# A change to a kernel

A Trainium2 kernel in raw Bass. Each change is traced through the code before it is run; then its result is given, and at the end why.

## The inputs

From the reference program:

~~~python
kernel_name = 'mk_cond_resid_d4_seqx_r8_c07b4d'
~~~

The reference program's inputs, by name, type and shape:

~~~text
x: float32 [32, 32, 256]
itok_B_1_198: int32 [32]
itok_B_0_6: int32 [32]
itok_Bx257_0_4111: int32 [32, 257]
itok_B_37_3939: int32 [32]
itok_B_0_15: int32 [32]
L0_cond_weights: float32 [200, 32, 32]
L1_cond_W: float32 [256, 256]
L1_cond_A: float32 [8, 16, 256]
L1_cond_Bm: float32 [8, 256, 16]
L1_cond_scalings: float32 [8]
L2_cond_Wq: float32 [256, 256]
L2_cond_Wk: float32 [128, 256]
L2_cond_Wv: float32 [128, 256]
L2_cond_Wo: float32 [256, 256]
L2_cond_q_norm_scale: float32 [32]
L2_cond_k_norm_scale: float32 [32]
L2_cond_k_blocks: float32 [4112, 4, 16, 32]
L2_cond_v_blocks: float32 [4112, 4, 16, 32]
L3_cond_W: float32 [16, 256, 256]
L3_cond_b: float32 [16, 256]
~~~

## The kernel

This version passes the check below. Parts that the changes do not touch are left out, as marked.

~~~python
from contextlib import ExitStack
import numpy as np
import concourse.bass as bass
from concourse import mybir
from concourse.alu_op_type import AluOpType as ALU
ACT = mybir.ActivationFunctionType
AX = mybir.AxisListType
F32 = mybir.dt.float32
BF16 = mybir.dt.bfloat16
I32 = mybir.dt.int32
P = 128
B, T, D = 32, 32, 256
KC = D // P
B4 = P // T
NT = B // B4
H, G, HD = 8, 4, 32
GS = H // G
KV = G * HD
BLOCK, WINDOW, NBLK = 16, 128, 257
SLOTS = 257
NPOOL = 16 * NBLK
SCALE = float(D) ** -0.5
EPS = 1e-6
THETA = 10000.0
ADAPTERS, RANK = 8, 16
EXPERTS = 16
WB = 11
KEYS = WB * BLOCK
KB = KEYS - P
BP, BT_ = P // BLOCK, WB - P // BLOCK
NU = 3
SEQS = (11, 11, 10)
PU = tuple(s * WB for s in SEQS)
UCOL = (0, PU[0], PU[0] + PU[1])
FLAT = B * WB
UNIT_OF = [b // SEQS[0] for b in range(B)]
NW = 3
NWI = B * NW
ROWS = NWI * BLOCK
NONE = 2000
PAIRS = B // 2
NE = 16
BIG = 1e30
TWO_PI_HI = 6.28125
TWO_PI_MID = 0.0019350051879882812
TWO_PI_LO = 2 * np.pi - TWO_PI_HI - TWO_PI_MID
ROUND = 12582912.0
PI_SAFE = 3.1415925
EARLY = ("unit_seq", "unit_blk", "unit_row", "wr_seq", "wr_blk", "wr_row", "in_tile", "quad", "inv")
# ... lines 50 to 88 left out
def program(nc, x, cond, adapter_idx, table, kv_lens, expert_ids, W0, W1, A1, B1, s1, Wq, Wk, Wv, Wo, q_norm, k_norm,
# ... lines 90 to 92 left out
    def sb(name, shape, dt=F32):
        return ctx.enter_context(nc.sbuf_tensor(name, shape, dt))
    def sem(name):
        return ctx.enter_context(nc.semaphore(name))
    with ctx:
        wr_rows = nc.dram_tensor("wr_rows", [ROWS, 2 * KV], F32).ap()
        wr_blocks = wr_rows.rearrange("(p o) c -> p (o c)", o=BLOCK)
        v_rows = nc.dram_tensor("v_rows", [NU, P * BLOCK, KV], F32).ap()
        cst = sb("cst", [P, cols.width])
        def C(name, parts=P, a=0, b=None):
            lo, hi = cols.at[name]
            return cst[0:parts, lo + a:(hi if b is None else lo + b)]
        ident = C("ident")
        ones = sb("ones", [P, P])
        eps = sb("eps", [P, 1])
        warm = sb("warm", [P, 2])
        natQ = sb("natQ", [P, 2 * 4 * D])
        nat = natQ[:, :].rearrange("p (c m d) -> p c m d", c=2, m=4)
        QT = natQ[:, :].rearrange("p (n b c) -> p n b c", n=NT, b=B4)
        natA = sb("natA", [P, D])
        natB = sb("natB", [P, KC, P])
        AT = sb("AT", [P, KC, P])
        BT = sb("BT", [P, D])
        WoT = sb("WoT", [P, GS, D])
        BKV = natA
# ... lines 118 to 124 left out
        xin_m = sb("xin_m", [P, NT * D])
# ... lines 126 to 130 left out
        kvn_m = sb("kvn_m", [P, NT * 2 * KV])
        kvn = kvn_m[:, :].rearrange("p (n c) -> p n c", n=NT)
        mixg = kvn_m[0:B, 0:T * T]
        S = kvn_m[:, 0:2 * 4 * KEYS].rearrange("p (i u j r) -> p i u j r", i=2, u=2, j=2)
# ... lines 135 to 139 left out
        PTA = x1_m[:, 0:2 * 4 * P].rearrange("p (i j u r) -> p i j u r", i=2, j=2, u=2)
        PTB = x1_m[:, 2 * 4 * P:2 * 4 * P + 2 * 2 * P].rearrange("p (i u r) -> p i u r", i=2, u=2)
# ... lines 142 to 145 left out
        qn_m = sb("qn_m", [P, NT * D])
        qn = qn_m[:, :].rearrange("p (n c) -> p n c", n=NT)
# ... lines 148 to 157 left out
        CH = BLOCK * 2 * KV
# ... lines 159 to 164 left out
        vm_m = sb("vm_m", [P, B * P])
        vt_m = sb("vt_m", [P, B * P])
        KT = kt_m[:, :].rearrange("p (b r) -> p b r", b=B)
        Vm = vm_m[:, :].rearrange("p (b c) -> p b c", b=B)
        Vt = vt_m[:, :].rearrange("p (b i c) -> p b i c", b=PAIRS, i=2)
        RAW = BLOCK * KV
        mask_m = sb("mask_m", [P, B * KEYS // 2])
        mask = mask_m[:, :].bitcast(BF16).rearrange("p (b r) -> p b r", b=B)
        raw = {(NU, 0): kvn_m[:, :], (NU, 1): mask_m[:, 0:RAW], (0, 0): vm_m[:, 0:RAW], (0, 1): vm_m[:, RAW:2 * RAW],
               (1, 0): kt_m[:, 0:RAW], (1, 1): kt_m[:, RAW:2 * RAW], (2, 0): xin_m[:, 0:RAW], (2, 1): vt_m[:, 0:RAW]}
        MB = 8
        dist = [t[:, 0:MB * KEYS].rearrange("p (b r) -> p b r", b=MB)
                for t in (xin_m, kvn_m, vm_m, vm_m[:, RAW:2 * RAW])]
        lens_i = sb("lens_i", [P, B], I32)
        cond_i = sb("cond_i", [B, 1], I32)
        adp_i = sb("adp_i", [P, B], I32)
# ... lines 181 to 207 left out
        mid = sb("mid", [P, B])
# ... lines 209 to 217 left out
        bank = [ctx.enter_context(nc.psum_tensor(f"bank{i}", [P, 512], F32)) for i in range(8)]
# ... lines 219 to 228 left out
        s_perm = {i: sem(f"blocks_permuted{i[0]}{i[1]}") for i in raw}
        s_base, s_new, s_patch = sem("writer_blocks_written"), sem("new_rows_written"), [sem(f"patched{u}") for u in range(NU)]
# ... lines 231 to 233 left out
        s_kvT, s_kvTk, s_aT, s_aTk, s_cmp, s_cmpk, s_qT, s_qTk, s_w1i, s_w1T, s_w1Tk, s_wop, s_woT, s_woTk = (sem(n) for n in (
            "kv_weights_turned", "kv_weights_kept", "lora_turned", "lora_kept", "composed", "composed_kept", "q_weights_turned",
            "q_weights_kept", "identity_added", "w1_turned", "w1_kept", "wo_permuted", "wo_turned", "wo_kept"))
        s_l0, s_x1A = sem("mix_done"), sem("x1_kept")
        s_xa, s_xas, s_l1, s_x2 = sem("down_done"), sem("down_kept"), sem("layer1_done"), sem("x2_kept")
# ... lines 239 to 242 left out
        s_kss, s_krt, s_qss, s_qrt, s_nstep, s_kready, s_qready = (sem(n) for n in (
            "k_sums_ready", "k_roots_ready", "q_sums_ready", "q_roots_ready", "norm_step", "k_ready", "q_ready"))
        s_mid, s_dist, s_dsq, s_mask = (sem(n) for n in ("middles_ready", "distances_ready", "distances_squared", "masks_ready"))
        s_vz = sem("v_tails_zeroed")
        s_vo, s_v = [sem(f"values_out{u}") for u in range(NU)], [sem(f"values_back{u}") for u in range(NU)]
        s_kt, s_ktk = sem("k_turned"), sem("k_turned_kept")
        s_qtr, s_qt = sem("q_turned"), sem("q_turned_kept")
# ... lines 250 to 261 left out
        def permutation(i):
            u, kv = i
            n = P if u < NU else NWI
            dst = blkp[u] if u < NU else blkw
            return dst[0:n, :].rearrange("p (o k g d) -> p k g o d", o=BLOCK, k=2, g=G)[:, kv, :, :, :], \
                raw[i][0:n, :].rearrange("p (g o d) -> p g o d", g=G, o=BLOCK)
        MIX_DVE, MIX_ACT = ((0, 0), (0, 1), (0, 2), (1, 0), (1, 1)), ((0, 3), (1, 2), (1, 3))
        KT_BANK = (3, 4, 0, 7)
        Q_BANK = (1, 2, 1, 2)
        QT_BANK, QT_STEP = (5, 6, 0, 7), {0: 2, 2: 3}
        L1_BANK = (5, 6)
        TURN, PV, PROJECT, LAYER3 = 1, 2, 4, 4
        KEEP_O, KEEP_X3, RESULT = 4, 5, 6
# ... lines 275 to 280 left out
        def _(sp):
            sp.dma_start(cond_i[:, :], cond.unsqueeze(1)).then_inc(s_cond, 16)
            sp.dma_start(lens_i[:, :], kv_lens.partition_broadcast(P)).then_inc(s_lens, 16)
            sp.dma_start(cst[:, 0:cols.early], consts[:, 0:cols.early]).then_inc(s_cst0, 16)
# ... lines 285 to 293 left out
            sp.dma_start(adp_i[:, :], adapter_idx.partition_broadcast(P)).then_inc(s_adp, 16)
            sp.dma_start(scal[:, :], s1.unsqueeze(1).broadcast_to([ADAPTERS, RANK])).then_inc(s_adp, 16)
            sp.dma_start(ids_i[:, :], expert_ids.partition_broadcast(P)).then_inc(s_ids, 16)
            for j, w in enumerate((q_norm, k_norm)):
# ... lines 298 to 300 left out
            for kv in range(2):
                sp.wait_ge(s_perm[NU, kv], 1)
            sp.dma_start(wr_blocks, blkw[0:NWI, :]).then_inc(s_base, 16)
            sp.wait_ge(s_ids, 16)
            def expert(b):
                if b < NE:
                    if b % 8 == 0:
                        u = (0, 2)[b // 8]
                        sp.wait_ge(s_kt, 4 * (u + 1))
                        sp.wait_ge(s_vo[u], 16)
                else:
                    sp.wait_ge(s_l3, (b - NE) // B4 + 1)
                e = sp.value_load(ids_i[0:1, b:b + 1], min_val=0, max_val=EXPERTS - 1)
                sp.dma_start(We(b), W3[bass.ds(e, 1), :, :].rearrange("e (c p) o -> p (e c) o", p=P)) \
                    .then_inc(s_we[b % NE // B4], 16)
            def values_out(u):
                sp.wait_ge(s_patch[u], 16)
                sp.dma_start(v_rows[u].rearrange("(p o) c -> p o c", o=BLOCK), by_o[u][:, :, 1, :]).then_inc(s_vo[u], 16)
# ... lines 319 to 355 left out
        def _(pool):
            ptt = pool.tensor_tensor
            steps = [0]
            def link(ins):
                steps[0] += 1
                ins.then_inc(s_ps, 1)
                pool.wait_ge(s_ps, steps[0])
# ... lines 363 to 369 left out
            def of_tokens(dst, src, add):
                link(ptt(sel8[:, :, :], src.rearrange("p (n b) -> p n b", b=B4), C("quad").unsqueeze(1).broadcast_to([P, NT, B4]), ALU.mult))
                link(ptt(sel8[:, :, 0:2], sel8[:, :, 0:2], sel8[:, :, 2:4], ALU.add))
                link(ptt(dst[:, :].unsqueeze(2), sel8[:, :, 0:1], sel8[:, :, 1:2], ALU.add))
                if add is not None:
                    link(ptt(dst[:, :], dst[:, :], add.broadcast_to([P, NT]), ALU.add))
# ... lines 376 to 378 left out
            ptt(ang[:, :, 0, :], pos[:, :].unsqueeze(2).broadcast_to([P, NT, HD // 2]),
                C("inv").unsqueeze(1).broadcast_to([P, NT, HD // 2]), ALU.mult).then_inc(s_an, 1)
            pool.wait_ge(s_tidx, 1)
            table_1 = table.rearrange("b s -> (b s)").unsqueeze(1)
# ... lines 383 to 386 left out
            def load_blocks(i):
                u, kv = i
                n = P
                pool.wait_ge(s_tab[u], 16)
                pool.indirect_dma_start(out=raw[i][0:n, :], out_offset=None, in_=(pool_k, pool_v)[kv],
                                        in_offset=bass.IndirectOffsetOnAxis(ap=tab_i[0:n, u:u + 1], axis=0)).then_inc(s_raw[i], 16)
# ... lines 393 to 396 left out
            load_blocks((2, 0))
            pool.wait_ge(s_vz, 1)
            load_blocks((2, 1))
            pool.wait_ge(s_wo_l, 16)
            for oc in range(KC):
                pool.tensor_copy(wo_s[:, oc, :].rearrange("p (s g d) -> p g s d", s=GS, g=G),
                                 nat[:, oc, 3, :].rearrange("p (g s d) -> p g s d", g=G, s=GS)).then_inc(s_wop, 1)
            pool.wait_ge(s_idf, 1)
            of_tokens(eid, idf[:, :], None)
            pool.sem_inc(s_eid, 1)
            pool.wait_ge(s_rowi, B4)
            pool.wait_ge(s_base, 16)
            for n in range(NT):
                if n % 4 == 0:
                    pool.wait_ge(s_kready, n // 4 + 1)
                    pool.wait_ge(s_vk, n // 4 + 1)
                pool.indirect_dma_start(out=wr_rows, out_offset=bass.IndirectOffsetOnAxis(ap=row_i[:, n:n + 1], axis=0),
                                        in_=kvn[:, n, :], in_offset=None, bounds_check=ROWS - 1, oob_is_err=False).then_inc(s_new, 16)
            pool.wait_ge(s_new, 16 * NT)
            pool.wait_ge(s_pidx, 1)
            for u in range(NU):
                for kv in range(2):
                    pool.wait_ge(s_perm[u, kv], 1)
                pool.indirect_dma_start(out=blkp[u][:, :], out_offset=None, in_=wr_blocks,
                                        in_offset=bass.IndirectOffsetOnAxis(ap=patch_i[:, u:u + 1], axis=0),
                                        bounds_check=NWI - 1, oob_is_err=False).then_inc(s_patch[u], 16)
            pool.wait_ge(s_mid, 1)
            pool.wait_ge(s_perm[2, 0], 1)
            for c in range(B // MB):
                ptt(dist[c], C("iota").unsqueeze(1).broadcast_to([P, MB, KEYS]),
                    mid[:, MB * c:MB * c + MB].unsqueeze(2).broadcast_to([P, MB, KEYS]), ALU.add).then_inc(s_dist, 1)
            pool.wait_ge(s_eidi, 1)
            def bias(n):
                if n == 0:
                    pool.wait_ge(s_kt, 8)
                    pool.wait_ge(s_vo[1], 16)
                pool.indirect_dma_start(out=be[:, n, :], out_offset=None, in_=b3,
                                        in_offset=bass.IndirectOffsetOnAxis(ap=eid_i[:, n:n + 1], axis=0)).then_inc(s_be[n // 4], 16)
            for p in range(PAIRS):
                pool.wait_ge(s_ri, p + 1)
                e_ = pr[:, p % 2, :, :].rearrange("p u r -> p (u r)").rearrange("p (i r) -> p i r", i=4)
                pool.tensor_tensor(e_, e_, ri[:, p % 2, :].unsqueeze(2).broadcast_to([P, 4, KEYS]),
                                   ALU.mult).then_inc(s_pn, 1)
                if p in (2, 3):
                    bias(2 * p - 4)
# ... lines 442 to 445 left out
        def _(act):
# ... lines 447 to 451 left out
            act.wait_ge(s_kvT, 1)
            act.copy(WkvT, square(0)).then_inc(s_kvTk, 1)
            act.wait_ge(s_mixz, 1)
            act.wait_ge(s_mixt, 1)
            for h, q in MIX_ACT:
                dst, src = mix_part(h, q)
                act.copy(dst, src).then_inc(s_mixA, 1)
            act.wait_ge(s_w1T, 1)
            act.copy(W1T, square(0)).then_inc(s_w1Tk, 1)
            act.wait_ge(s_aT, 1)
            act.copy(AT[:, :, :], bank[3][:, 0:D].rearrange("p (c o) -> p c o", c=KC)).then_inc(s_aTk, 1)
            act.copy(BT[:, :], bank[3][:, D:2 * D]).then_inc(s_aTk, 1)
            act.wait_ge(s_cmp, 1)
            act.copy(WkvT, square(1)).then_inc(s_cmpk, 1)
            act.copy(BKV[:, :], bank[2][:, 0:D]).then_inc(s_cmpk, 1)
            def keep_x1(h):
                for c in range(KC):
                    act.wait_ge(s_l0, 2 * h + c + 1)
                    act.copy(x1T[:, c, 512 * h:512 * h + 512], bank[(5, 6, 4, 3)[2 * h + c]][:, :]).then_inc(s_x1A, 1)
            def permute(i):
                dst, src = permutation(i)
                act.wait_ge(s_raw[i], 16)
                act.copy(dst, src).then_inc(s_perm[i], 1)
            def keep_k(i):
                act.wait_ge(s_kp, i + 1)
                b_ = bank[1 + i][:, :].rearrange("p (t c) -> p t c", t=4)
                if i == 0:
                    act.wait_ge(s_perm[NU, 0], 1)
                act.activation(ksq[:, 4 * i:4 * i + 4, :], b_, ACT.Square).then_inc(s_kk, 1)
                act.copy(kvn[:, 4 * i:4 * i + 4, 0:KV], b_).then_inc(s_kk, 1)
            def keep_v(i):
                act.wait_ge(s_vp, i + 1)
                act.copy(kvn[:, 4 * i:4 * i + 4, KV:2 * KV], bank[3 + i][:, :].rearrange("p (t c) -> p t c", t=4)).then_inc(s_vk, 1)
            def root_k(h):
                act.wait_ge(s_kss, h + 1)
                act.activation(rstdk[:, 4 * h:4 * h + 4, :], ssk[:, 4 * h:4 * h + 4, :], ACT.Sqrt,
                               bias=eps[:, 0:1], scale=1.0 / HD).then_inc(s_krt, 1)
            def keep_qn(t):
                act.wait_ge(s_qp, t + 1)
                if t == 0:
                    act.wait_ge(s_woT, 1)
                b_ = bank[Q_BANK[t]][:, :].rearrange("p (j c) -> p j c", j=2)
                act.copy(qn[:, 2 * t:2 * t + 2, :], b_).then_inc(s_qk, 1)
                if t >= 2:
                    act.wait_ge(s_qss, t - 1)
                else:
                    act.wait_ge(s_kss, 2)
                    act.wait_ge(s_kready, 2)
                act.activation(q_sq(t).rearrange("p n h e -> p n (h e)"), b_, ACT.Square).then_inc(s_qk, 1)
            def root_q(h):
                act.wait_ge(s_qss, h + 1)
                act.activation(rstd[:, 2 * h:2 * h + 2, :], ssq[:, 2 * h:2 * h + 2, :], ACT.Sqrt,
                               bias=eps[:, 0:1], scale=1.0 / HD).then_inc(s_qrt, 1)
            def keep_qt(i):
                act.wait_ge(s_qtr, i + 1)
                for j in range(2):
                    act.copy(QT[:, 2 * i + j, :, :].rearrange("p b (s t) -> p s b t", s=GS),
                             bank[QT_BANK[i]][:, j * D:j * D + D].rearrange("p (s b t) -> p s b t", s=GS, b=B4)).then_inc(s_qt, 1)
            def keep_x2(k):
                act.wait_ge(s_l1, k + 1)
                act.copy(x2T[:, k % 2, 512 * (k // 2):512 * (k // 2) + 512], bank[L1_BANK[k % 2]][:, :]).then_inc(s_x2, 1)
            def keep_kt(c):
                u = c // 4
                act.wait_ge(s_kt, c + 1)
                dst = kt_m[:, SEQS[0] * u * KEYS:SEQS[0] * u * KEYS + PU[u] * BLOCK].rearrange("p (j o) -> p j o", o=BLOCK)
                act.copy(dst[:, :, 4 * (c % 4):4 * (c % 4) + 4],
                         bank[KT_BANK[c % 4]][:, :].rearrange("p (o j) -> p j o", o=4)[:, 0:PU[u], :]).then_inc(s_ktk, 1)
            keep_x1(0)
            keep_x1(1)
            act.wait_ge(s_qT, 1)
            for kc in range(KC):
                act.copy(WqT[:, kc, :, :].rearrange("p s (g d) -> p s g d", g=G),
                         bank[7][:, kc * D:(kc + 1) * D].rearrange("p (g s d) -> p s g d", g=G, s=GS)).then_inc(s_qTk, 1)
            act.wait_ge(s_ar, 1)
            act.activation(trig[:, :, :, :], ang[:, :, :, :], ACT.Sin).then_inc(s_tr, 1)
            act.activation(warm[:, 0:1], eps[:, 0:1], ACT.Sqrt)
            act.wait_ge(s_ids, 16)
            act.copy(idf[:, :], ids_i[:, :]).then_inc(s_idf, 1)
            def square_dist(c):
                act.wait_ge(s_dist, c + 1)
                act.activation(dist[c], dist[c], ACT.Square).then_inc(s_dsq, 1)
            keep_k(0)
            root_k(0)
# ... lines 535 to 541 left out
            permute((1, 1))
            act.wait_ge(s_woT, 1)
            act.copy(WoT[:, :, :], square(0)).then_inc(s_woTk, 1)
            keep_x2(0)
            keep_x2(1)
            keep_qn(0)
            root_q(0)
            keep_qn(1)
            root_q(1)
            keep_x2(2)
            keep_x2(3)
            act.wait_ge(s_perm[2, 1], 1)
            act.activation(vt_m[:, 0:RAW], ones[:, 0:1].broadcast_to([P, RAW]), ACT.Copy, scale=0.0).then_inc(s_vz, 1)
            keep_qn(2)
            root_q(2)
            for c in range(4):
                if c == 0:
                    act.wait_ge(s_perm[1, 0], 1)
                    act.wait_ge(s_perm[1, 1], 1)
                keep_kt(c)
            keep_qt(0)
            keep_qn(3)
            square_dist(0)
            root_q(3)
            square_dist(1)
            act.activation(warm[:, 1:2], eps[:, 0:1], ACT.Exp)
            for c in range(4, 8):
                keep_kt(c)
            square_dist(2)
            for c in range(8, 12):
                keep_kt(c)
            square_dist(3)
            keep_qt(1)
            for n in range(PAIRS + TURN):
                if n < PAIRS:
                    for u in range(2):
# ... lines 578 to 582 left out
                            act.activation(pr_seq(n % 2, u, j), S[:, n % 2, u, j, :], ACT.Exp,
                                           bias=nb[:, n % 2, 2 * u + j:2 * u + j + 1], scale=-1.0,
                                           accum_out=rs[:, n % 2, 2 * u + j:2 * u + j + 1]).then_inc(s_exp, 1)
                if n in QT_STEP:
                    keep_qt(QT_STEP[n])
                p = n - TURN
                if 0 <= p < PAIRS:
                    act.wait_ge(s_pt, 2 * p + 1)
                    if p >= 2:
                        act.wait_ge(s_pv, p - 1)
                    act.copy(PTA[:, p % 2, :, :, :], bank[5 + p % 2][:, :].rearrange("p (j u r) -> p j u r", j=2, u=2)).then_inc(s_pta, 1)
                    act.wait_ge(s_pt, 2 * p + 2)
                    act.copy(PTB[:, p % 2, :, :], bank[1][:, 0:2 * P].rearrange("p (u r) -> p u r", u=2)).then_inc(s_ptb, 1)
        @block.vector
        def _(dve):
            ix = [0]
            def step(ins):
                ix[0] += 1
                ins.then_inc(s_ix, 1)
                dve.wait_ge(s_ix, ix[0])
            def side(ins):
                ix[0] += 1
                ins.then_inc(s_ix, 1)
            def settle():
                dve.wait_ge(s_ix, ix[0])
# ... lines 608 to 667 left out
            def scale_down(h):
                dve.wait_ge(s_xa, h + 1)
                if h == 0:
                    dve.wait_ge(s_am, 1)
                    dve.wait_ge(s_mix, 5)
                    dve.wait_ge(s_mixA, 3)
                tt(xaT[:, 512 * h:512 * h + 512].rearrange("p (b t) -> p b t", t=T),
                   bank[5 + h][:, :].rearrange("p (b t) -> p b t", t=T),
                   amask[:, 16 * h:16 * h + 16].unsqueeze(2).broadcast_to([P, 16, T]), ALU.mult).then_inc(s_xas, 1)
            def permute(i):
                dst, src = permutation(i)
                dve.wait_ge(s_raw[i], 16)
                if i[0] == 2:
                    dve.wait_ge(s_base, 16)
                cp(dst, src).then_inc(s_perm[i], 1)
            def rotations(j):
                for k in range(2):
                    for hf in range(2):
                        e = slice(HD // 2 * hf, HD // 2 * hf + HD // 2)
                        tt(rot[:, j, k, :, e], trig[:, :, 1 - k, :],
                           ns[:, j, k, e].unsqueeze(1).broadcast_to([P, NT, HD // 2]), ALU.mult).then_inc(s_rt, 1)
# ... lines 689 to 694 left out
            CNT = FLAT + NWI
# ... lines 696 to 704 left out
            step(stt(wr[:, 3, 0:BLOCK], C("wr_o", NWI), own[:, 1:2], wr[:, 1, 0:BLOCK], ALU.add, ALU.mult))
            tt(at_row[:, :, :], at_row[:, :, :], wr[:, 3, 0:BLOCK].unsqueeze(2).broadcast_to([NWI, BLOCK, T]), ALU.mult).then_inc(s_val, 1)
            scale_down(1)
            permute((NU, 1))
# ... lines 709 to 720 left out
            rotations(1)
            stt(mid[:, :], rlen[:, :], -1.0, C("half").broadcast_to([P, B]), ALU.mult, ALU.add).then_inc(s_mid, 1)
            nstep = [0]
            def nlink(ins):
                nstep[0] += 1
                ins.then_inc(s_nstep, 1)
                dve.wait_ge(s_nstep, nstep[0])
            def norm_rotate(j, i, n0, nt, nh, heads, sq, cosp, sinp, ss, rr, ready, rooted, kept, done):
                tiles = slice(n0, n0 + nt)
                whole = [P, nt, nh, HD]
                table_of = lambda k: rot[:, j, k, tiles, :].unsqueeze(2).broadcast_to(whole)
                e0, e1 = slice(0, HD // 2), slice(HD // 2, HD)
                def sums():
                    dve.wait_ge(kept, 2 * i + 2)
                    red(ss[:, tiles, :], sq, AX.X, ALU.add).then_inc(ready, 1)
                def rotate():
                    dve.wait_ge(rooted, i + 1)
                    nlink(dve.reciprocal(rr[:, tiles, :], rr[:, tiles, :]))
                    nlink(tt(heads, heads, rr[:, tiles, :].unsqueeze(3).broadcast_to(whole), ALU.mult))
                    nstep[0] += 1
                    tt(cosp, heads, table_of(0), ALU.mult).then_inc(s_nstep, 1)
                    nlink(tt(sinp, heads, table_of(1), ALU.mult))
                    nstep[0] += 2
                    tt(heads[:, :, :, e0], cosp[:, :, :, e0], sinp[:, :, :, e1], ALU.add).then_inc(s_nstep, 1)
                    tt(heads[:, :, :, e1], cosp[:, :, :, e1], sinp[:, :, :, e0], ALU.add).then_inc(s_nstep, 1)
                    dve.wait_ge(s_nstep, nstep[0])
                    dve.sem_inc(done, 1)
                return sums, rotate
            k_part = [norm_rotate(1, h, 4 * h, 4, G, k_heads(h), k_sq(h), k_sq(h), k_sin(h), ssk, rstdk, s_kss, s_krt, s_kk, s_kready)
                      for h in range(2)]
            q_part = [norm_rotate(0, i, 2 * i, 2, H, q_heads(i), q_sq(i), q_cos, q_sin, ssq, rstd, s_qss, s_qrt, s_qk, s_qready)
# ... lines 752 to 755 left out
                    .then_inc(s_rowi, 1)
            k_part[0][0]()
            dve.wait_ge(s_rt, 4)
            k_part[0][1]()
            k_part[1][0]()
            k_part[1][1]()
            permute((2, 0))
            permute((2, 1))
            rotations(0)
            dve.wait_ge(s_eid, 1)
            cp(eid_i[:, :], eid[:, :]).then_inc(s_eidi, 1)
            dve.wait_ge(s_rt, 8)
            def masks(c):
                dve.wait_ge(s_dsq, c + 1)
                stt(mask[:, MB * c:MB * c + MB, :], dist[c], (WINDOW / 2) ** 2, C("neg").unsqueeze(2).broadcast_to([P, MB, KEYS]),
                    ALU.is_ge, ALU.mult).then_inc(s_mask, 1)
            for i in range(4):
                q_part[i][0]()
                q_part[i][1]()
            for c in range(B // MB):
                masks(c)
            for n in range(PAIRS + RESULT):
                if n < PAIRS:
                    if n == 0:
                        dve.wait_ge(s_mask, B // MB)
                    if n >= 2:
                        dve.wait_ge(s_exp, 4 * (n - 1))
                    dve.wait_ge(s_sc, n + 1)
                    for u in range(2):
# ... lines 785 to 807 left out
                if g is not None:
                    dve.wait_ge(s_pv, 2 * g + 2)
                    if g >= 2:
                        dve.wait_ge(s_wo, g - 1)
                    cp(oT[:, g % 2, :, :, :].rearrange("p b s t -> p b (s t)"),
                       bank[0][:, 0:D].rearrange("p (b c) -> p b c", b=B4)).then_inc(s_ot, 1)
        @block.tensor
        def _(pe):
            mm, tr = pe.matmul, pe.transpose
            def turn_square(j, src, m):
                for kc in range(KC):
                    for oc in range(KC):
                        c0 = kc * D + oc * P
                        i_ = tr(bank[j][:, c0:c0 + P], src[:, oc, m, kc * P:(kc + 1) * P], ident)
                return i_
            def mix_down(h):
                pe.wait_ge(s_mix, (3, 5)[h])
                pe.wait_ge(s_mixA, (1, 3)[h])
                pe.wait_ge(s_x, 32)
                if h == 1:
                    pe.wait_ge(s_aTk, 2)
                for c in range(KC):
                    for t in range(4):
                        i_ = mm(bank[(5, 6, 4, 3)[2 * h + c]][:, t * P:(t + 1) * P], xin[:, 4 * h + t, c * P:(c + 1) * P],
                                mix[:, 4 * h + t, :], start=True, stop=True)
                    i_.then_inc(s_l0, 1)
            def down(h):
                pe.wait_ge(s_x1A, 2 * (h + 1))
                for kc in range(KC):
                    i_ = mm(bank[5 + h][:, :], AT[:, kc, :], x1T[:, kc, 512 * h:512 * h + 512], start=(kc == 0), stop=(kc == KC - 1))
                i_.then_inc(s_xa, 1)
# ... lines 839 to 852 left out
            def layer1(k):
                oc, h = k % 2, k // 2
                if k == 0:
                    pe.wait_ge(s_w1Tk, 1)
                    pe.wait_ge(s_aTk, 2)
                if k >= 2:
                    pe.wait_ge(s_x2, k - 1)
                o = bank[L1_BANK[k % 2]]
                for kc in range(KC):
                    mm(o[:, :], W1T[:, kc, oc * P:(oc + 1) * P], x1T[:, kc, 512 * h:512 * h + 512], start=(kc == 0), stop=False)
                mm(o[:, :], BT[:, oc * P:(oc + 1) * P], xaT[:, 512 * h:512 * h + 512], start=False, stop=True).then_inc(s_l1, 1)
            def project_q(i):
                pe.wait_ge(s_x2, 2 * (i // 2) + 2)
                if i < 2:
                    pe.wait_ge(s_kk, 2 * i + 2)
                else:
                    pe.wait_ge(s_qk, 2 * (i - 1))
                if i == 0:
                    pe.wait_ge(s_qTk, 2)
                for t in (2 * i, 2 * i + 1):
                    o = bank[Q_BANK[i]][:, (t % 2) * D:(t % 2) * D + D]
                    for kc in range(KC):
                        i_ = mm(o, x2T[:, kc, t * P:(t + 1) * P], WqT[:, kc, :, :].rearrange("p s c -> p (s c)"),
                                start=(kc == 0), stop=(kc == KC - 1))
                i_.then_inc(s_qp, 1)
            def turn_q(i):
                pe.wait_ge(s_qready, i + 1)
                if i < 2:
                    pe.wait_ge(s_x2, 4)
                elif i == 2:
                    pe.wait_ge(s_ktk, 11)
                else:
                    pe.wait_ge(s_ktk, 12)
                for j in range(2):
                    for c in range(GS):
                        i_ = tr(bank[QT_BANK[i]][:, j * D + c * P:j * D + c * P + P], qn[:, 2 * i + j, c * KV:(c + 1) * KV], ident)
                i_.then_inc(s_qtr, 1)
            def turn_k(c):
                u = c // 4
                if c % 4 == 0:
                    pe.wait_ge(s_patch[u], 16)
                if c >= 4:
                    pe.wait_ge(s_ktk, c - 3)
                elif c < 2:
                    pe.wait_ge(s_vk, c + 1)
                elif c == 2:
                    pe.wait_ge(s_woTk, 1)
                else:
                    pe.wait_ge(s_qTk, 2)
                for o in range(4):
                    i_ = tr(bank[KT_BANK[c % 4]][:, o * P:o * P + PU[u]], by_o[u][0:PU[u], 4 * (c % 4) + o, 0, :], ident[0:PU[u], 0:PU[u]])
                i_.then_inc(s_kt, 1)
            def scores(p):
                if p == 0:
                    pe.wait_ge(s_qk, 8)
                    pe.wait_ge(s_ktk, 10)
                for j in range(2):
                    pe.wait_ge(s_ktk, 4 * (UNIT_OF[2 * p + j] + 1))
                if p % 4 == 0:
                    pe.wait_ge(s_qt, p // 2 + 4 if p // 4 < 1 else 2 * (p // 4 + 1))
                if p:
                    pe.wait_ge(s_mx, 4 * p - 2)
                for j in range(2):
                    b = 2 * p + j
                    for u in range(2):
                        for k in range(2):
                            h = slice(HD * (2 * u + k), HD * (2 * u + k) + HD)
                            i_ = mm(bank[2 + (2 * p + u) % 3][GS * T * k:GS * T * k + GS * T, j * KEYS:(j + 1) * KEYS],
                                    QT[h, b // B4, b % B4, :], KT[h, b, :], start=True, stop=True)
                i_.then_inc(s_sc, 1)
            def turn_probs(p):
# ... lines 924 to 926 left out
                else:
                    pe.wait_ge(s_qt, 4)
                for j in range(2):
                    for u in range(2):
                        i_ = tr(bank[5 + p % 2][:, (2 * j + u) * P:(2 * j + u + 1) * P], pr_main(p % 2, u, j), ident)
                i_.then_inc(s_pt, 1)
                if p >= 1:
                    pe.wait_ge(s_ptb, p)
                for u in range(2):
                    i_ = tr(bank[1][:, u * P:(u + 1) * P], pr_tails(p % 2, u), ident)
                i_.then_inc(s_pt, 1)
            def pv(p):
                pe.wait_ge(s_pta, p + 1)
                pe.wait_ge(s_ptb, p + 1)
                if p == 0:
                    pe.wait_ge(s_qt, 6)
                if p % 2 == 0 and p:
                    pe.wait_ge(s_ot, p // 2)
                pe.wait_ge(s_v[UNIT_OF[2 * p]], 64)
                pe.wait_ge(s_v[UNIT_OF[2 * p + 1]], 64)
                for j in range(2):
                    b = 2 * p + j
                    for tail in range(2):
                        for k in range(G):
                            o = bank[0][HD * k:HD * k + HD, (b % B4) * GS * T:(b % B4 + 1) * GS * T]
                            c = slice(GS * T * (k % 2), GS * T * (k % 2) + GS * T)
                            v = slice(HD * k, HD * k + HD)
                            if not tail:
                                mm(o, Vm[:, b, v], PTA[:, p % 2, j, k // 2, c], start=True, stop=False)
                            else:
                                i_ = mm(o, Vt[:, p, j, v], PTB[:, p % 2, k // 2, c], start=False, stop=True)
                i_.then_inc(s_pv, 1)
            def project(g):
                pe.wait_ge(s_ot, g + 1)
                if g:
                    pe.wait_ge(s_res, g)
                else:
                    pe.wait_ge(s_qt, 8)
                for oc in range(KC):
                    for s in range(GS):
                        i_ = mm(bank[7][:, oc * P:(oc + 1) * P], WoT[:, s, oc * P:(oc + 1) * P], oT[:, g % 2, :, s, :],
                                start=(s == 0), stop=(s == GS - 1))
                i_.then_inc(s_wo, 1)
            def layer3(g):
                pe.wait_ge(s_x3, g + 1)
                o = bank[7][:, D:2 * D]
                for kc in range(KC):
                    mm(o[:, kc * P:(kc + 1) * P], x3T[:, g % 2, kc, :], ident, start=(kc == 0), stop=False, skip_group_check=True)
                for j in range(B4):
                    b = B4 * g + j
                    pe.wait_ge(s_we[b % NE // B4], 16 * B4 * (b // NE + 1))
                    for kc in range(KC):
                        i_ = mm(o[T * j:T * j + T, :], x3T[:, g % 2, kc, T * j:T * j + T], We(b)[:, kc, :],
                                start=False, stop=(kc == KC - 1), skip_group_check=True)
                i_.then_inc(s_l3, 1)
# ... lines 982 to 997 left out
            for oc in range(KC):
                i_ = mm(bank[2][:, 0:D], natB[:, oc, :], WkvT[:, oc, :], start=(oc == 0), stop=(oc == KC - 1))
            i_.then_inc(s_cmp, 1)
            mix_down(0)
            mix_down(1)
# ... lines 1003 to 1012 left out
            CNT = FLAT + NWI
# ... lines 1014 to 1030 left out
            project_kv(1, 1)
            pe.wait_ge(s_wop, KC)
            pe.wait_ge(s_rowi, B4)
            for s in range(GS):
                for oc in range(KC):
# ... lines 1036 to 1044 left out
            project_q(2)
            for c in range(4):
                turn_k(c)
            turn_q(0)
            project_q(3)
            for c in range(4, 12):
                turn_k(c)
            turn_q(1)
            scores(0)
            for n in range(PAIRS + LAYER3 - 1):
                if n + 1 < PAIRS:
                    scores(n + 1)
                if n in QT_STEP:
                    turn_q(QT_STEP[n])
                g = group_at(n, PROJECT)
                if g is not None:
                    project(g)
# ... lines 1062 to 1067 left out
_INS = ["x", "itok_B_1_198", "itok_B_0_6", "itok_Bx257_0_4111", "itok_B_37_3939", "itok_B_0_15", "L0_cond_weights",
# ... lines 1069 to 1071 left out
def kernel(**inputs):
# ... lines 1073 to 1076 left out
    for name in _INS:
        a = np.ascontiguousarray(inputs[name])
        arrays[f"in_{name}"] = a
        args.append(nc.dram_tensor(f"in_{name}", a.shape, mybir.dt.from_np(a.dtype), kind="ExternalInput").ap())
    c = Columns().data
    arrays["in_consts"] = c
    args.append(nc.dram_tensor("in_consts", c.shape, F32, kind="ExternalInput").ap())
    args.append(nc.dram_tensor("out", (B, T, D), F32, kind="ExternalOutput").ap())
# ... lines 1085 to 1088 left out
~~~

## The check

Each version is built for the chip and then run in the instruction-level simulator with its race detector on. The run must end, and the outputs must be finite and agree with the reference within bounds. A version can fail by a data race, a semaphore race, a deadlock, NaN or inf, wrong values, a read of memory that it has not written, or a refusal by the build. The simulator fills memory that was never written with NaN and refuses most reads of bytes that still belong to an earlier tile. The race detector takes semaphore waits and drains, with what follows from them, as order. Queue order serves between TensorE's matmuls and transposes, except in the row-tile case below; on another engine it does not order a compute instruction's write after an earlier compute instruction's read, whatever the distance. It also counts as data races, when nothing orders them, two engines on one PSUM bank and 32-partition quadrant, reads included; two matmuls from different row tiles of one tiling mode into one bank and quadrant; and two Pool instructions in which different Q7 cores both read or both write the same 16 partitions, the cores being counted from each operand's start partition. A wait on an engine's compute instruction covers its earlier compute instructions. Most reads of SBUF or PSUM bytes last written under another tensor's name are refused, padding included.

## Change 1, to the kernel above

~~~diff
--- before.py
+++ after.py
@@ -174,7 +174,7 @@
                (1, 0): kt_m[:, 0:RAW], (1, 1): kt_m[:, RAW:2 * RAW], (2, 0): xin_m[:, 0:RAW], (2, 1): vt_m[:, 0:RAW]}
         MB = 8
         dist = [t[:, 0:MB * KEYS].rearrange("p (b r) -> p b r", b=MB)
-                for t in (xin_m, kvn_m, vm_m, vm_m[:, RAW:2 * RAW])]
+                for t in (natQ, qn_m[:, KC * D:], vm_m, vm_m[:, RAW:2 * RAW])]
         lens_i = sb("lens_i", [P, B], I32)
         cond_i = sb("cond_i", [B, 1], I32)
         adp_i = sb("adp_i", [P, B], I32)
@@ -268,7 +268,8 @@
         MIX_DVE, MIX_ACT = ((0, 0), (0, 1), (0, 2), (1, 0), (1, 1)), ((0, 3), (1, 2), (1, 3))
         KT_BANK = (3, 4, 0, 7)
         Q_BANK = (1, 2, 1, 2)
-        QT_BANK, QT_STEP = (5, 6, 0, 7), {0: 2, 2: 3}
+        QT_BANK = (5, 6)
+        QT_STEP = {4: 4, 5: 5, 7: 6, 8: 7}
         L1_BANK = (5, 6)
         TURN, PV, PROJECT, LAYER3 = 1, 2, 4, 4
         KEEP_O, KEEP_X3, RESULT = 4, 5, 6
@@ -401,6 +402,15 @@
             for oc in range(KC):
                 pool.tensor_copy(wo_s[:, oc, :].rearrange("p (s g d) -> p g s d", s=GS, g=G),
                                  nat[:, oc, 3, :].rearrange("p (g s d) -> p g s d", g=G, s=GS)).then_inc(s_wop, 1)
+            def distances(c):
+                ptt(dist[c], C("iota").unsqueeze(1).broadcast_to([P, MB, KEYS]),
+                    mid[:, MB * c:MB * c + MB].unsqueeze(2).broadcast_to([P, MB, KEYS]), ALU.add).then_inc(s_dist, 1)
+            pool.wait_ge(s_mid, 1)
+            pool.wait_ge(s_wop, KC)
+            pool.wait_ge(s_qT, 1)
+            pool.wait_ge(s_cmp, 1)
+            distances(0)
+            distances(1)
             pool.wait_ge(s_idf, 1)
             of_tokens(eid, idf[:, :], None)
             pool.sem_inc(s_eid, 1)
@@ -412,6 +422,9 @@
                     pool.wait_ge(s_vk, n // 4 + 1)
                 pool.indirect_dma_start(out=wr_rows, out_offset=bass.IndirectOffsetOnAxis(ap=row_i[:, n:n + 1], axis=0),
                                         in_=kvn[:, n, :], in_offset=None, bounds_check=ROWS - 1, oob_is_err=False).then_inc(s_new, 16)
+            for kv in range(2):
+                pool.wait_ge(s_perm[0, kv], 1)
+            distances(2)
             pool.wait_ge(s_new, 16 * NT)
             pool.wait_ge(s_pidx, 1)
             for u in range(NU):
@@ -420,11 +433,7 @@
                 pool.indirect_dma_start(out=blkp[u][:, :], out_offset=None, in_=wr_blocks,
                                         in_offset=bass.IndirectOffsetOnAxis(ap=patch_i[:, u:u + 1], axis=0),
                                         bounds_check=NWI - 1, oob_is_err=False).then_inc(s_patch[u], 16)
-            pool.wait_ge(s_mid, 1)
-            pool.wait_ge(s_perm[2, 0], 1)
-            for c in range(B // MB):
-                ptt(dist[c], C("iota").unsqueeze(1).broadcast_to([P, MB, KEYS]),
-                    mid[:, MB * c:MB * c + MB].unsqueeze(2).broadcast_to([P, MB, KEYS]), ALU.add).then_inc(s_dist, 1)
+            distances(3)
             pool.wait_ge(s_eidi, 1)
             def bias(n):
                 if n == 0:
@@ -490,6 +499,8 @@
                 act.wait_ge(s_qp, t + 1)
                 if t == 0:
                     act.wait_ge(s_woT, 1)
+                elif t == 1:
+                    act.wait_ge(s_mask, 2)
                 b_ = bank[Q_BANK[t]][:, :].rearrange("p (j c) -> p j c", j=2)
                 act.copy(qn[:, 2 * t:2 * t + 2, :], b_).then_inc(s_qk, 1)
                 if t >= 2:
@@ -502,11 +513,10 @@
                 act.wait_ge(s_qss, h + 1)
                 act.activation(rstd[:, 2 * h:2 * h + 2, :], ssq[:, 2 * h:2 * h + 2, :], ACT.Sqrt,
                                bias=eps[:, 0:1], scale=1.0 / HD).then_inc(s_qrt, 1)
-            def keep_qt(i):
-                act.wait_ge(s_qtr, i + 1)
-                for j in range(2):
-                    act.copy(QT[:, 2 * i + j, :, :].rearrange("p b (s t) -> p s b t", s=GS),
-                             bank[QT_BANK[i]][:, j * D:j * D + D].rearrange("p (s b t) -> p s b t", s=GS, b=B4)).then_inc(s_qt, 1)
+            def keep_qt(t, b_):
+                act.wait_ge(s_qtr, t + 1)
+                act.copy(QT[:, t, :, :].rearrange("p b (s t) -> p s b t", s=GS),
+                         b_.rearrange("p (s b t) -> p s b t", s=GS, b=B4)).then_inc(s_qt, 1)
             def keep_x2(k):
                 act.wait_ge(s_l1, k + 1)
                 act.copy(x2T[:, k % 2, 512 * (k // 2):512 * (k // 2) + 512], bank[L1_BANK[k % 2]][:, :]).then_inc(s_x2, 1)
@@ -542,16 +552,17 @@
             permute((1, 1))
             act.wait_ge(s_woT, 1)
             act.copy(WoT[:, :, :], square(0)).then_inc(s_woTk, 1)
+            square_dist(0)
+            square_dist(1)
             keep_x2(0)
             keep_x2(1)
             keep_qn(0)
             root_q(0)
             keep_qn(1)
+            square_dist(2)
             root_q(1)
             keep_x2(2)
             keep_x2(3)
-            act.wait_ge(s_perm[2, 1], 1)
-            act.activation(vt_m[:, 0:RAW], ones[:, 0:1].broadcast_to([P, RAW]), ACT.Copy, scale=0.0).then_inc(s_vz, 1)
             keep_qn(2)
             root_q(2)
             for c in range(4):
@@ -559,19 +570,17 @@
                     act.wait_ge(s_perm[1, 0], 1)
                     act.wait_ge(s_perm[1, 1], 1)
                 keep_kt(c)
-            keep_qt(0)
+            act.wait_ge(s_mask, 1)
+            for t in range(2):
+                keep_qt(t, bank[QT_BANK[0]][:, t * D:t * D + D])
             keep_qn(3)
-            square_dist(0)
+            square_dist(3)
             root_q(3)
-            square_dist(1)
             act.activation(warm[:, 1:2], eps[:, 0:1], ACT.Exp)
-            for c in range(4, 8):
+            for c in range(4, 12):
                 keep_kt(c)
-            square_dist(2)
-            for c in range(8, 12):
-                keep_kt(c)
-            square_dist(3)
-            keep_qt(1)
+            for t in range(2):
+                keep_qt(2 + t, bank[QT_BANK[1]][:, t * D:t * D + D])
             for n in range(PAIRS + TURN):
                 if n < PAIRS:
                     for u in range(2):
@@ -583,8 +592,6 @@
                             act.activation(pr_seq(n % 2, u, j), S[:, n % 2, u, j, :], ACT.Exp,
                                            bias=nb[:, n % 2, 2 * u + j:2 * u + j + 1], scale=-1.0,
                                            accum_out=rs[:, n % 2, 2 * u + j:2 * u + j + 1]).then_inc(s_exp, 1)
-                if n in QT_STEP:
-                    keep_qt(QT_STEP[n])
                 p = n - TURN
                 if 0 <= p < PAIRS:
                     act.wait_ge(s_pt, 2 * p + 1)
@@ -593,6 +600,8 @@
                     act.copy(PTA[:, p % 2, :, :, :], bank[5 + p % 2][:, :].rearrange("p (j u r) -> p j u r", j=2, u=2)).then_inc(s_pta, 1)
                     act.wait_ge(s_pt, 2 * p + 2)
                     act.copy(PTB[:, p % 2, :, :], bank[1][:, 0:2 * P].rearrange("p (u r) -> p u r", u=2)).then_inc(s_ptb, 1)
+                    if n in QT_STEP:
+                        keep_qt(QT_STEP[n], bank[1][:, D:2 * D])
         @block.vector
         def _(dve):
             ix = [0]
@@ -733,19 +742,21 @@
                 def sums():
                     dve.wait_ge(kept, 2 * i + 2)
                     red(ss[:, tiles, :], sq, AX.X, ALU.add).then_inc(ready, 1)
-                def rotate():
+                def scale():
                     dve.wait_ge(rooted, i + 1)
                     nlink(dve.reciprocal(rr[:, tiles, :], rr[:, tiles, :]))
                     nlink(tt(heads, heads, rr[:, tiles, :].unsqueeze(3).broadcast_to(whole), ALU.mult))
+                def turn():
                     nstep[0] += 1
                     tt(cosp, heads, table_of(0), ALU.mult).then_inc(s_nstep, 1)
                     nlink(tt(sinp, heads, table_of(1), ALU.mult))
+                def add():
                     nstep[0] += 2
                     tt(heads[:, :, :, e0], cosp[:, :, :, e0], sinp[:, :, :, e1], ALU.add).then_inc(s_nstep, 1)
                     tt(heads[:, :, :, e1], cosp[:, :, :, e1], sinp[:, :, :, e0], ALU.add).then_inc(s_nstep, 1)
                     dve.wait_ge(s_nstep, nstep[0])
                     dve.sem_inc(done, 1)
-                return sums, rotate
+                return sums, scale, turn, add
             k_part = [norm_rotate(1, h, 4 * h, 4, G, k_heads(h), k_sq(h), k_sq(h), k_sin(h), ssk, rstdk, s_kss, s_krt, s_kk, s_kready)
                       for h in range(2)]
             q_part = [norm_rotate(0, i, 2 * i, 2, H, q_heads(i), q_sq(i), q_cos, q_sin, ssq, rstd, s_qss, s_qrt, s_qk, s_qready)
@@ -756,28 +767,35 @@
                     .then_inc(s_rowi, 1)
             k_part[0][0]()
             dve.wait_ge(s_rt, 4)
-            k_part[0][1]()
-            k_part[1][0]()
-            k_part[1][1]()
+            for piece in (*k_part[0][1:], *k_part[1]):
+                piece()
             permute((2, 0))
             permute((2, 1))
+            dve.wait_ge(s_perm[2, 1], 1)
+            dve.memset(vt_m[:, 0:RAW], 0.0).then_inc(s_vz, 1)
+            def masks(c):
+                dve.wait_ge(s_dsq, c + 1)
+                stt(mask[:, MB * c:MB * c + MB, :], dist[c], (WINDOW / 2) ** 2, C("neg").unsqueeze(2).broadcast_to([P, MB, KEYS]),
+                    ALU.is_ge, ALU.mult).then_inc(s_mask, 1)
+            masks(0)
+            masks(1)
             rotations(0)
             dve.wait_ge(s_eid, 1)
             cp(eid_i[:, :], eid[:, :]).then_inc(s_eidi, 1)
             dve.wait_ge(s_rt, 8)
-            def masks(c):
-                dve.wait_ge(s_dsq, c + 1)
-                stt(mask[:, MB * c:MB * c + MB, :], dist[c], (WINDOW / 2) ** 2, C("neg").unsqueeze(2).broadcast_to([P, MB, KEYS]),
-                    ALU.is_ge, ALU.mult).then_inc(s_mask, 1)
-            for i in range(4):
-                q_part[i][0]()
-                q_part[i][1]()
-            for c in range(B // MB):
-                masks(c)
+            for piece in q_part[0]:
+                piece()
+            masks(2)
+            for piece in q_part[1]:
+                piece()
+            q_part[2][0]()
+            masks(3)
+            q_part[3][0]()
             for n in range(PAIRS + RESULT):
                 if n < PAIRS:
                     if n == 0:
                         dve.wait_ge(s_mask, B // MB)
+                        dve.wait_ge(s_new, 16 * NT)
                     if n >= 2:
                         dve.wait_ge(s_exp, 4 * (n - 1))
                     dve.wait_ge(s_sc, n + 1)
@@ -811,6 +829,8 @@
                         dve.wait_ge(s_wo, g - 1)
                     cp(oT[:, g % 2, :, :, :].rearrange("p b s t -> p b (s t)"),
                        bank[0][:, 0:D].rearrange("p (b c) -> p b c", b=B4)).then_inc(s_ot, 1)
+                if n < 6:
+                    q_part[2 + n // 3][1 + n % 3]()
         @block.tensor
         def _(pe):
             mm, tr = pe.matmul, pe.transpose
@@ -875,17 +895,10 @@
                         i_ = mm(o, x2T[:, kc, t * P:(t + 1) * P], WqT[:, kc, :, :].rearrange("p s c -> p (s c)"),
                                 start=(kc == 0), stop=(kc == KC - 1))
                 i_.then_inc(s_qp, 1)
-            def turn_q(i):
-                pe.wait_ge(s_qready, i + 1)
-                if i < 2:
-                    pe.wait_ge(s_x2, 4)
-                elif i == 2:
-                    pe.wait_ge(s_ktk, 11)
-                else:
-                    pe.wait_ge(s_ktk, 12)
-                for j in range(2):
-                    for c in range(GS):
-                        i_ = tr(bank[QT_BANK[i]][:, j * D + c * P:j * D + c * P + P], qn[:, 2 * i + j, c * KV:(c + 1) * KV], ident)
+            def turn_q(t, b_):
+                pe.wait_ge(s_qready, t // 2 + 1)
+                for c in range(GS):
+                    i_ = tr(b_[:, c * P:c * P + P], qn[:, t, c * KV:(c + 1) * KV], ident)
                 i_.then_inc(s_qtr, 1)
             def turn_k(c):
                 u = c // 4
@@ -932,14 +945,16 @@
                 i_.then_inc(s_pt, 1)
                 if p >= 1:
                     pe.wait_ge(s_ptb, p)
+                    if p + TURN - 1 in QT_STEP:
+                        pe.wait_ge(s_qt, QT_STEP[p + TURN - 1] + 1)
                 for u in range(2):
                     i_ = tr(bank[1][:, u * P:(u + 1) * P], pr_tails(p % 2, u), ident)
+                if p + TURN in QT_STEP:
+                    turn_q(QT_STEP[p + TURN], bank[1][:, D:2 * D])
                 i_.then_inc(s_pt, 1)
             def pv(p):
                 pe.wait_ge(s_pta, p + 1)
                 pe.wait_ge(s_ptb, p + 1)
-                if p == 0:
-                    pe.wait_ge(s_qt, 6)
                 if p % 2 == 0 and p:
                     pe.wait_ge(s_ot, p // 2)
                 pe.wait_ge(s_v[UNIT_OF[2 * p]], 64)
@@ -960,8 +975,6 @@
                 pe.wait_ge(s_ot, g + 1)
                 if g:
                     pe.wait_ge(s_res, g)
-                else:
-                    pe.wait_ge(s_qt, 8)
                 for oc in range(KC):
                     for s in range(GS):
                         i_ = mm(bank[7][:, oc * P:(oc + 1) * P], WoT[:, s, oc * P:(oc + 1) * P], oT[:, g % 2, :, s, :],
@@ -1045,17 +1058,18 @@
             project_q(2)
             for c in range(4):
                 turn_k(c)
-            turn_q(0)
+            pe.wait_ge(s_x2, 4)
+            for t in range(2):
+                turn_q(t, bank[QT_BANK[0]][:, t * D:t * D + D])
             project_q(3)
             for c in range(4, 12):
                 turn_k(c)
-            turn_q(1)
+            for t in range(2):
+                turn_q(2 + t, bank[QT_BANK[1]][:, t * D:t * D + D])
             scores(0)
             for n in range(PAIRS + LAYER3 - 1):
                 if n + 1 < PAIRS:
                     scores(n + 1)
-                if n in QT_STEP:
-                    turn_q(QT_STEP[n])
                 g = group_at(n, PROJECT)
                 if g is not None:
                     project(g)
~~~

### Trace

1. Hunks in the diff's order.
- `dist[0]` moves from `xin_m` to `natQ`, and `dist[1]` from `kvn_m` to `qn_m[:, 512:]`. Width is 8*176 = 1408 columns.
- `QT_BANK` shrinks to (5, 6). `QT_STEP` becomes {4:4, 5:5, 7:6, 8:7}, step to query tile.
- Pool: `distances(c)` is split. 0 and 1 come after the `wo_s` copies, 2 after the scatters, 3 after the patches.
- ACT: `keep_qn(1)` waits `s_mask` 2. `keep_qt(t, b_)` handles one tile. The squares move earlier, and the `vt_m` zeroing leaves. In the loop, `keep_qt` reads `bank[1][:, D:2 * D]` after the PTB copy.
- DVE: `rotate` is split into scale, turn and add. A memset of `vt_m` is added, the masks are interleaved, `s_new` is waited at n = 0, and q parts 2 and 3 are finished over n = 0..5.
- PE: `turn_q(t, b_)` handles one tile. Tiles 4..7 go to the upper half of bank 1 inside `turn_probs`. The `s_qt` waits in `pv` and `project` go.

2. Does `dist[0]` fit and meet free bytes? `natQ` has 2048 columns and `dist[0]` takes 0..1407, which is QT tiles 0 to 5. Pool waits `s_wop` 2, `s_qT` 1 and `s_cmp` 1 before writing, so the Wo copies and the Wq transposes are complete. PE work issued before `s_cmp` is covered too. The other readers of `nat` are partly in left-out lines. The later QT writer waits `act.wait_ge(s_mask, 1)`, so mask 0 has consumed `dist[0]`.

3. Does `dist[1]` fit? `qn_m` has 2048 columns and the piece is 512..1919. `keep_qn(0)` writes 0..511, which is disjoint. `keep_qn(1)` starts at 512 and waits `s_mask` 2. The other names over `qn_m` are in left-out lines.

4. `dist[2]` and `dist[3]` lie in `vm_m`, over raw (0,0) and (0,1). `distances(2)` follows both `s_perm[0, kv]` waits, and `distances(3)` comes later still. Both areas are therefore read out first.

5. Mask writes now come early. Can `masks(0)` overwrite raw (NU,1) in `mask_m` while DVE's own `permute((NU, 1))` still reads it? The chain is permute, then `stt(mid ...)` with `s_mid`, then Pool's wait, `s_dist`, ACT's square, `s_dsq`, and DVE's wait. The wait on `s_mid` covers the earlier permute, so the order holds.

6. `s_vz`: Pool waits for 1 before `load_blocks((2, 1))`, while the printed increment follows `s_perm[2, 1]`, which needs that load. In the passing code the same cycle would appear, so another increment must sit in a left-out line. The count is unchanged: one ACT increment becomes one DVE increment. The memset waits `s_perm[2, 1]`, so the raw read precedes it.

7. Could the prelude deadlock?
- Pool at `distances(0)` needs `s_mid`, which DVE issues before k_part; the printed lines before it need nothing Pool issues later.
- ACT's `square_dist(0)` and `(1)` then run, DVE makes masks 0 and 1, and `keep_qn(1)` finds `s_mask` 2.
- DVE's q_part[0] needs `root_q(0)`, which is ahead of `keep_qn(1)`.
- `square_dist(2)` needs `distances(2)`, which needs `s_kready` 2, already given. Mask 2 precedes q_part[1].
- `keep_qn(3)` waits `s_qss` 2 from q_part[1], then `square_dist(3)` lets mask 3 go, then q_part[3] sums feed `root_q(3)`.

No cycle appears in the printed lines.

8. Counts of `s_qt`. The prelude gives 4. `scores(0)` and `scores(4)` ask for 4, which covers tiles 0..3. `scores(8)` asks for 6; tiles 4 and 5 are kept at ACT steps n = 4 and 5. `scores(12)` asks for 8; tiles 6 and 7 are kept at n = 7 and 8. `turn_q(4)` waits `s_qready` 3, given at the end of DVE n = 2. Tiles 6 and 7 wait for 4, given at n = 5, while PE is at p = 6. The counts agree.

9. Bank 1 across pairs. At p = 3, p + TURN = 4, so tile 4 is turned. At p = 4 PE waits `s_ptb` 4 and `s_qt` 5 before its tail transposes, so ACT's read of tile 4 is done. p = 5 waits for 6, p = 7 for 7 and p = 8 for 8. Reuse between pairs is ordered.

10. Bank 1 within a pair, p = 3. The PE lines are:
`i_ = tr(bank[1][:, u * P:(u + 1) * P], pr_tails(p % 2, u), ident)`
`turn_q(QT_STEP[p + TURN], bank[1][:, D:2 * D])`
`i_.then_inc(s_pt, 1)`

Which instruction carries `s_pt`? `turn_q` has its own local `i_` and returns nothing. The outer `i_` is still the last tail transpose at u = 1, issued before the query transposes. So `s_pt` reaches 2p + 2 = 8 when that tail transpose completes. The text position of `then_inc` after the call does not move it.

11. What does ACT do on that count? With `s_pt` at 8 it runs `act.copy(PTB[:, p % 2, :, :], bank[1][:, 0:2 * P]...)`, reading bank 1 on every quadrant that PTB spans. PE meanwhile passes `pe.wait_ge(s_qready, 3)` and writes two transposes to bank 1, columns 256..511, on the same quadrants. Is there an order either way? PE's wait is only `s_ptb >= 3`, for the previous pair, and ACT signals its own copy as the fourth. ACT waits `s_qtr` only later, in `keep_qt` after the PTB copy. `s_qready` comes from DVE's q_part[2] at n = 2, well before this copy. Nothing orders the pair.

12. Do disjoint columns help? The Trainium skill's PSUM page says the collision goes by bank and 32-partition quadrant, whatever the addresses, and that a TensorE write against a ScalarE read raises `PSUM_COLLISION`. Columns 0..255 against 256..511 of one 2 KiB bank therefore conflict. The same holds at p = 4, 6 and 7.

13. Remaining places. `pv` and `project` lose their `s_qt` waits for 6 and 8; those protected banks 0 and 7, which queries no longer use. Banks 5 and 6 for tiles 0..3 follow `s_x2` 4, and `turn_probs` retains a wait of `s_qt` 4. The scratch `q_cos` and `q_sin`, now live to n = 5, is bound in left-out lines and stays open. The new `s_new` wait before `S` is harmless.

14. Weighing. The prelude counts and buffers close as far as printed. The bank 1 conflict between PE's `turn_q` and ACT's PTB copy is unordered on every schedule and is met first at p = 3. No printed line forces a hang before it. The forecast is a data race report on PSUM bank 1.

Verdict before the run: it fails with a data race (chance of passing: 4 in 100).

### Result

The version failed with a data race.

~~~text
PsumBankConflict: PSUM bank conflict (core 0): Activation READ(bank5) and the earlier PE WRITE(bank5) both use PSUM bank 5, partitions 0-31, and nothing orders them: the earlier instruction is PE instruction #163 and engine Activation is only synchronized with PE instructions through #161.
Prior Instruction I-1827 :  PE Matmult out=[dt.float32@bank5_set+384:[[512, 128], [1, 128]]] in=[dt.float32@cst_set+157:[[593, 128], [1, 128]], dt.float32@qn_m_set+384:[[2048, 128], [1, 128]]] start_tensor_calc=True stop_tensor_calc=True is_transpose=True tile_size=(128, 128) tile_position=(0, 0)  update:S[q_turned]++1
Current Instruction I-890 : ACT TensorCopy wait:S[q_turned]>=1 out=[dt.float32@natQ_set:[[2048, 128], [32, 2], [64, 4], [1, 32]]] in=[dt.float32@bank5_set:[[512, 128], [1, 256]]]  update:S[q_turned_kept]++1
~~~

## Trying a fix

ACT's I-890 copies bank 5, columns 0 to 255, after s_qtr (`q_turned`) reaches 1. PE's I-1827 writes the same bank at +384 from `qn_m` column 384. That is tile 1's second transpose, PE #163; ACT is ordered only through #161, the end of tile 0. The change set this off by replacing one increment per two-tile bank with `turn_q(t, b_)` and `keep_qt(t, b_)` per tile. Disjoint columns do not help. Tiles 2 and 3 repeat it in bank 6. Each first copy needs both tiles' counts, 2 and 4. In `turn_probs`, the query transposes follow the tail transpose that carries `s_pt`, so ACT's PTB copy meets them in bank 1, as steps 10 to 12 hold. Issuing them before the tails lets the existing increment cover them.

~~~diff
--- before.py
+++ after.py
@@ -572,4 +572,5 @@
                 keep_kt(c)
             act.wait_ge(s_mask, 1)
+            act.wait_ge(s_qtr, 2)
             for t in range(2):
                 keep_qt(t, bank[QT_BANK[0]][:, t * D:t * D + D])
@@ -580,4 +581,5 @@
             for c in range(4, 12):
                 keep_kt(c)
+            act.wait_ge(s_qtr, 4)
             for t in range(2):
                 keep_qt(2 + t, bank[QT_BANK[1]][:, t * D:t * D + D])
@@ -948,8 +950,8 @@
                     if p + TURN - 1 in QT_STEP:
                         pe.wait_ge(s_qt, QT_STEP[p + TURN - 1] + 1)
+                if p + TURN in QT_STEP:
+                    turn_q(QT_STEP[p + TURN], bank[1][:, D:2 * D])
                 for u in range(2):
                     i_ = tr(bank[1][:, u * P:(u + 1) * P], pr_tails(p % 2, u), ident)
-                if p + TURN in QT_STEP:
-                    turn_q(QT_STEP[p + TURN], bank[1][:, D:2 * D])
                 i_.then_inc(s_pt, 1)
             def pv(p):
~~~

Both transposed tiles now precede ACT's first read of bank 5 or 6. In bank 1 the last tail transpose follows the query tile, so `s_pt` covers both, while `s_ptb` and `s_qt` protect the next write. The `s_qready` waits are satisfied by DVE steps 2 and 5, before pairs 3 and 6 need them, so no new cycle appears. Scratch `q_cos` and `q_sin`, bound in left-out lines and now used inside the loop, remains the chief risk. Chance of passing: 76 in 100.

The patched version passed the check.

The pass confirms that the three hunks together leave no reported fault; no hunk was tested alone, and the patched version was not run on a chip. The patch cures the reported race, and by the code the one in bank 1. Tile 0's and tile 2's copies give up overlap with the next tile's transposes, and a PTB copy gives up overlap with the query transposes of its pair. Scratch `q_cos` and `q_sin`, named as the chief risk, raised no report.

## Why change 1 failed

The deciding rule stands on the Trainium skill's PSUM page: two engines conflict by bank and 32-partition quadrant, even at disjoint columns. Before the change, `keep_qt(i)` waited for an increment that followed both tiles' transposes, and the query tiles of the pair loop did not use bank 1.

A chip can be harmed: the PSUM page gives a TensorE write against a ScalarE read as a `PSUM_COLLISION`, with wrong data read.

The trace in hindsight. The kind of failure was forecast rightly, but from a different place than the one reported. Steps 10 to 12 decided it on bank 1, a real second fault by the same rule. No run reported it, and the patched version orders it. Step 14 is false in "The prelude counts and buffers close as far as printed", and its forecast of a report on bank 1 missed, because the prelude's race comes before the pair loop. Steps 8 and 13 counted `s_qt` and the bank reuse but never tested the per-tile `s_qtr` wait against the shared bank. Step 6 inferred an unseen `s_vz` increment. The first run got past that Pool wait, since ACT waits for `s_mask` 1 just before the `keep_qt` it reached, and that count needs `distances(0)`, issued after `load_blocks((2, 1))`. The scratch that step 13 left open passed unchanged in the patched version.

To carry over. When a PSUM evacuation is split into smaller pieces with finer semaphore counts, check that each TensorE write to the same bank and quadrant, not only to the columns read, is ordered with each copy: either the copy's wait covers the write, or the write waits for the copy.
